# A change to a kernel

A Trainium2 kernel in raw Bass. Each change is traced through the code before it is run; then its result is given, and at the end why.

## The inputs

From the reference program:

~~~python
kernel_name = 'mk_conv_attn_hybrid_d2_conv_nchw384_r4_ec6125'
~~~

The reference program's inputs, by name, type and shape:

~~~text
x: float32 [16, 96, 16, 16]
L0_conv_weight_coord: float32 [1, 4, 2]
L0_conv_radius: float32 [1, 4, 1, 1]
L0_conv_weights: float32 [1, 96, 4]
L1_attn_w_attn: float32 [96, 288]
L1_attn_w_proj: float32 [96, 96]
L1_ffn_W1: float32 [384, 96]
L1_ffn_b1: float32 [384]
L1_ffn_W2: float32 [96, 384]
L1_ffn_b2: float32 [96]
~~~

## The kernel

This version passes the check below. Parts that the changes do not touch are left out, as marked.

~~~python
from contextlib import ExitStack
import numpy as np
import concourse.bass as bass
from concourse import mybir
F32 = mybir.dt.float32
BF16 = mybir.dt.bfloat16
ALU = mybir.AluOpType
ACT = mybir.ActivationFunctionType
AX = mybir.AxisListType
ds = bass.ds
P = 128
B, C, SIDE = 16, 96, 16
T = SIDE * SIDE
NT = T // P
HEADS = 6
HD = C // HEADS
KSIZE = 11
POINTS = 4
PAIRS = B // 2
HID = 4 * C
HC = HID // P
QGROUPS = 5
GB = B // QGROUPS
GT = GB * T
FIRST = 2 * T
SPANS = [slice(0, FIRST), slice(FIRST, GT)]
TILES = [range(0, FIRST // P), range(FIRST // P, GT // P)]
GN_GROUP = 3
W1_ROWS = HID // QGROUPS
W2_ROWS = C // QGROUPS
GN_EPS, LN_EPS, Q_EPS, QB = 1e-5, 1e-5, 1e-5, 128.0
NEG = -1e30
SLOTS = [(0, 0), (0, 1), (0, 2), (1, 0), (1, 1), (2, 0)]
KROWS = len(SLOTS) * HD
GN_COLS = [slice(0, 2), slice(2, 8), slice(8, B)]
X_LOADS = [slice(0, 2), slice(2, 8), slice(8, 12), slice(12, B)]
LN2_COLS = [slice(g * GB * NT, min(g + 2, QGROUPS) * GB * NT) for g in range(0, QGROUPS, 2)]
RING = 6
def shape_constants():
    lin = np.linspace(-1.0, 1.0, KSIZE).astype(np.float32)
    pad = KSIZE // 2
    row = np.arange(P)
    ix, o = row % SIDE, np.arange(SIDE)
    dx = ix[:, None] - o[None] + pad
    gx = np.where((dx >= 0) & (dx < KSIZE), lin[np.clip(dx, 0, KSIZE - 1)], np.float32(1e30))
    gy = []
    for half in range(NT):
        iy = half * (P // SIDE) + row // SIDE
        dy = iy[:, None] - o[None] + pad
        gy.append(np.where((dy >= 0) & (dy < KSIZE), lin[np.clip(KSIZE - 1 - dy, 0, KSIZE - 1)], np.float32(1e30)))
    inv = (1.0 / np.float32(10000.0) ** (np.arange(0, HD, 2, dtype=np.float32) / np.float32(HD))).astype(np.float32)
    ang = np.repeat(np.arange(T, dtype=np.float32)[:, None] * inv[None], 2, axis=1)
    sign = np.where(np.arange(HD) % 2 == 0, -1.0, 1.0).astype(np.float32)
    lay = lambda t: np.tile(t.reshape(NT, P, 1, HD), (1, 1, 2 * HEADS, 1)).transpose(1, 0, 2, 3).reshape(P, -1)
    same = np.zeros((P, C), np.float32)
    c = np.arange(C)
    same[:C] = (c[:, None] // GN_GROUP == c[None] // GN_GROUP)
    parts = [gx, gy[0], gy[1], lay(np.cos(ang)), lay(np.sin(ang) * sign), same]
    return np.ascontiguousarray(np.concatenate([a.astype(np.float32) for a in parts], axis=1))
N_GRID = SIDE + NT * SIDE
N_ROPE = NT * 2 * C
O_COS, O_SIN, O_SAME = N_GRID, N_GRID + N_ROPE, N_GRID + 2 * N_ROPE
N_CONST = O_SAME + C
def build(nc, x, weight_coord, radius, conv_w, w_attn, w_proj, w1, b1, w2, b2, const, out):
    x_v = x.rearrange("b c h w -> c b (h w)")
    out_v = out.rearrange("b c h w -> c b (h w)")
    with ExitStack() as ctx:
        def sb(name, shape, dt=F32):
            return ctx.enter_context(nc.sbuf_tensor(name, shape, dt))
        def sem(name):
            return ctx.enter_context(nc.semaphore(name))
# ... lines 72 to 83 left out
        ident = sb("ident", [P, P])
# ... lines 85 to 90 left out
        gn_st = sb("gn_st", [C, B, 6])
        gn_mv = sb("gn_mv", [C, B, 2])
        gn_tmp = sb("gn_tmp", [C, 3, B])
        gn_mean = sb("gn_mean", [C, B])
# ... lines 95 to 102 left out
        wa = sb("wa", [C, 3 * C])
        wp = sb("wp", [C, C])
        centre = sb("centre", [C, C])
# ... lines 106 to 113 left out
        x_all = stack[0:C, :, :, :, :].rearrange("p r h s n -> p (r h s n)").bitcast(F32)[:, 0:B * T]
        x_all = x_all.rearrange("c (b n) -> c b n", b=B)
# ... lines 116 to 130 left out
        w1_b = sb("w1_b", [C + 1, HID])
        w2_in = sb("w2_in", [C, HID])
        w2_b = sb("w2_b", [P, HC, C])
# ... lines 134 to 156 left out
        bank = ctx.enter_context(nc.psum_tensor("bank", [P, 8, 512], F32))
        s_xall = [sem(f"s_xall{i}") for i in range(4)]
# ... lines 159 to 162 left out
        s_ident = sem("s_ident")
# ... lines 164 to 169 left out
        s_centre = sem("s_centre")
        s_wac = sem("s_wac")
        s_wacopy = sem("s_wacopy")
        s_gshift = sem("s_gshift")
# ... lines 174 to 176 left out
        s_gvar = sem("s_gvar")
# ... lines 178 to 182 left out
        s_gst = sem("s_gst")
        s_gmv = sem("s_gmv")
        s_gps = sem("s_gps")
        s_gnsteps = sem("s_gnsteps")
        s_grstd = sem("s_grstd")
        s_wtr = sem("s_wtr")
        s_wcopy = sem("s_wcopy")
# ... lines 190 to 266 left out
        s_out = sem("s_out")
        s_t2last = sem("s_t2last")
        s_last = sem("s_last")
        s_last_store = sem("s_last_store")
        s_store = [sem(f"s_store{i}") for i in range(2)]
        block = ctx.enter_context(nc.Block())
        def wait(eng, semaphore, count):
            if isinstance(count, int) and count <= 0:
                return
            eng.wait_ge(semaphore, count)
        def run(step, start, last):
            for n in range(start, last):
                step(0, n)
        @block.sync
        def _(sp):
            sp.dma_start(x_all[:, X_LOADS[0], :], x_v[:, X_LOADS[0], :]).then_inc(s_xall[0], 16)
            sp.dma_start(cst[:, 0:N_GRID], const[:, 0:N_GRID]).then_inc(s_small, 16)
            sp.dma_start(cst[:, O_SAME:N_CONST], const[:, O_SAME:N_CONST]).then_inc(s_same, 16)
            for k in range(2):
                sp.dma_start(x_ring[:, k, :, :], x_v[:, 2 * k:2 * k + 2, :]).then_inc(s_xr[k], 16)
            sp.dma_start(x_all[:, X_LOADS[2], :], x_v[:, X_LOADS[2], :]).then_inc(s_xall[2], 16)
            sp.wait_ge(s_ones16, 1)
            sp.dma_start(stack[KROWS:KROWS + 1, :, :, 1, :].rearrange("o r h n -> o (r h) n"), ones16[:]
                         ).then_inc(s_kones, 16)
            sp.dma_start(cst[:, O_COS:O_SAME], const[:, O_COS:O_SAME]).then_inc(s_ropet, 16)
            sp.dma_start(wa[:], w_attn).then_inc(s_weights, 16)
            sp.dma_start(wp[:], w_proj).then_inc(s_weights, 16)
            def load_x(i, n0):
                wait(sp, s_cv, n0 - 1 + 2 * i)
                b = 2 * n0 + 4 * i
                sp.dma_start(x_ring[:, n0 % 2, :, :], x_v[:, ds(b, 2), :]).then_inc(s_xr[n0 % 2], 16)
            with sp.Fori(0, PAIRS // 2 - 1) as i:
                for u in range(2):
                    load_x(i, 2 + u)
            sp.wait_ge(s_xn, PAIRS)
            def stack_image(b):
                slot = b % RING
                sp.wait_ge(s_p0, b + 1)
                sp.wait_ge(s_p1, b + 1)
                sp.wait_ge(s_p2, b + 1)
                wait(sp, s_sk, HEADS * (b - RING + 1))
                for r, (kp, qp) in enumerate(SLOTS):
                    q_part = parts[0:C, ds((b * 6 + qp) * T, T)]
                    src = bass.AP(q_part.tensor, q_part.offset, [q_part.ap[0], [(3 + kp - qp) * T, 2], [1, T]])
                    dst = stack[r * HD:(r + 1) * HD, slot, :, :, :].rearrange("d h s n -> d (h s n)")
                    sp.dma_start(dst, src).then_inc(s_stack[slot], 16)
            def max_row(b):
                slot = b % RING
                sp.wait_ge(s_mtc, b + 1)
                for t in range(NT):
                    sp.dma_start(stack[KROWS:KROWS + 1, slot, :, 0, t * P:(t + 1) * P],
                                 nmax_t[t * HEADS:(t + 1) * HEADS, b % 2, :]).then_inc(s_mrow[slot], 16)
            for b in range(RING):
                stack_image(b)
            max_row(0)
            max_row(1)
            for b in range(2, B):
                max_row(b)
                if b + RING - 2 < B:
                    stack_image(b + RING - 2)
            for g in range(QGROUPS):
                if g == QGROUPS - 1:
                    sp.wait_ge(s_last, 1)
                    sp.dma_start(out_v[:, B - 1, :], last_out).then_inc(s_last_store, 16)
                sp.wait_ge(s_out, 2 * (g + 1))
                sp.dma_start(out_v[:, g * GB:(g + 1) * GB, :],
                             out_ring[:, g % 2, :].rearrange("c (b n) -> c b n", b=GB)).then_inc(s_store[g % 2], 16)
            sp.wait_ge(s_store[0], 16 * 3)
            sp.wait_ge(s_store[1], 16 * 2)
            sp.wait_ge(s_last_store, 16)
        @block.gpsimd
        def _(pool):
# ... lines 339 to 342 left out
            nc.gpsimd.affine_select(out=ident[:], in_=ident[:], compare_op=ALU.not_equal, fill=1.0, base=0,
                                    pattern=[[-1, P]], channel_multiplier=1).then_inc(s_ident, 1)
            nc.gpsimd.affine_select(out=mask[:], in_=mask[:], compare_op=ALU.is_ge, fill=NEG, base=0,
                                    pattern=[[-1, P]], channel_multiplier=1)
# ... lines 347 to 349 left out
            nc.gpsimd.memset(ones[:], 1.0).then_inc(s_setup, 1)
            def gn_rstds(k):
                cols = GN_COLS[k]
                pool.wait_ge(s_gvar, k + 1)
                nc.gpsimd.tensor_tensor(gn_rstd[:, cols], gn_tmp[:, 2, cols], mhalf[0:C, cols],
                                        ALU.pow).then_inc(s_grstd, 1)
            gn_rstds(0)
            nc.gpsimd.memset(v_ring[:], 1.0).then_inc(s_vones, 1)
            gn_rstds(1)
            gn_rstds(2)
            def sines(i, n0, u):
                b = 2 * (n0 + 2 * i) + u
                wait(pool, s_qk, b + 1)
                wait(pool, s_rope, b - 1)
                swapped = qk_ring[:, u, :].rearrange("p (n t) -> p n t", t=2)[:, :, ::-1]
                nc.gpsimd.tensor_tensor(rs_ring[:, u, :].rearrange("p (n t) -> p n t", t=2), swapped,
                                        cst[:, O_SIN:O_SIN + N_ROPE].rearrange("p (n t) -> p n t", t=2),
                                        ALU.mult).then_inc(s_rsin, 1)
            def third(i, n0, u):
                b = 2 * (n0 + 2 * i) + u
                wait(pool, s_p1, b + 1)
                nc.gpsimd.tensor_tensor(parts_v[:, ds(2 * b, 2), 2, :], rest_ring[:, u], parts_v[:, ds(2 * b, 2), 1, :],
                                        ALU.subtract).then_inc(s_p2, 1)
            def ln_rstds(i, n0):
                wait(pool, s_lnvar, n0 + 2 * i + 1)
                nc.gpsimd.tensor_tensor(ln_rstd[:, n0 % 2, :], ln_var[:, n0 % 2, :], mhalf[:, 0:4],
                                        ALU.pow).then_inc(s_lnrstd, 1)
            pool.wait_ge(s_ropet, 16)
            def step_a(i, n0):
                if n0 >= 1:
                    ln_rstds(i, n0 - 1)
                if n0 >= 2:
                    sines(i, n0 - 2, 0)
                if n0 >= 3:
                    third(i, n0 - 3, 1)
                if n0 >= 2:
                    sines(i, n0 - 2, 1)
                    third(i, n0 - 2, 0)
            run(step_a, 0, PAIRS)
            def select(b, hp):
                pool.wait_ge(s_exp, HEADS * b + 2 * (hp + 1))
                v = pt_ring[:, b % 2, 2 * hp:2 * hp + 2, 0:2 * P]
                nc.gpsimd.affine_select(out=v, in_=v, compare_op=ALU.is_ge, fill=0.0, base=0,
                                        pattern=[[0, 2], [0, 2], [1, P]], channel_multiplier=-1).then_inc(s_sel, 1)
# ... lines 394 to 407 left out
            def second_rstd(k):
                cols = LN2_COLS[k]
                pool.wait_ge(s_l2var, k + 1)
                nc.gpsimd.tensor_tensor(ln2_rstd[:, cols], ln2_var[:, cols], mhalf[:, cols],
                                        ALU.pow).then_inc(s_l2rstd, 1)
# ... lines 413 to 434 left out
            def limit_output(g):
                pool.wait_ge(s_sc2, g + 1)
                y = y2_ring[:, g % 2, :]
                nc.gpsimd.tensor_scalar(y, y, lim2[0:C, 1:2], lim2[0:C, 2:3], ALU.min, ALU.max).then_inc(s_clip2, 1)
# ... lines 439 to 445 left out
        @block.scalar
        def _(act):
            act.dma_start(wc_bc[:], weight_coord.rearrange("o p k -> o (p k)").broadcast_to([P, POINTS * 2])).then_inc(s_small, 16)
            act.dma_start(rad_bc[:], radius.rearrange("o p a b -> o (p a b)").broadcast_to([P, POINTS])).then_inc(s_small, 16)
            act.dma_start(cw_in.rearrange("p c k -> p (c k)"),
                          conv_w.rearrange("o c k -> o (c k)").broadcast_to([P, C * POINTS])).then_inc(s_cw, 16)
            act.dma_start(x_all[:, X_LOADS[1], :], x_v[:, X_LOADS[1], :]).then_inc(s_xall[1], 16)
            act.dma_start(x_all[:, X_LOADS[3], :], x_v[:, X_LOADS[3], :]).then_inc(s_xall[3], 16)
            act.dma_start(w1_in[:], w1.rearrange("(c p) k -> p c k", p=P)).then_inc(s_weights, 16)
            act.dma_start(w2_in[:], w2).then_inc(s_weights, 16)
            act.dma_start(w1_b[C:C + 1, :], b1.rearrange("(o c) -> o c", o=1)).then_inc(s_weights, 16)
            act.dma_start(b2_s[:], b2.rearrange("(c o) -> c o", o=1), allow_slow_non_contiguous=True).then_inc(s_weights, 16)
            def normalise(i, n0):
                j, s = n0 + 2 * i, n0 % 2
                wait(act, s_xnt, j - 1)
                for u in range(2):
                    b = 2 * j + u
                    last = nc.scalar.activation(xn_ring[:, s, u, :],
                                                x_all[:, ds(b, 1), :].rearrange("c o n -> c (o n)"), ACT.Identity,
                                                bias=gn_shift[:, ds(b, 1)], scale=gn_rstd[:, ds(b, 1)])
                last.then_inc(s_xn, 1)
            def cone_relu(p):
                act.wait_ge(s_cone, p + 1)
                m = toep[:, p].rearrange("p t y x -> p (t y x)")
                nc.scalar.activation(m, m, ACT.Relu).then_inc(s_toep, 1)
            cone_relu(0)
            act.wait_ge(s_gshift, 1)
            normalise(0, 0)
            cone_relu(1)
            cone_relu(2)
            cone_relu(3)
            act.wait_ge(s_gshift, 2)
            normalise(0, 1)
            act.wait_ge(s_wac, 1)
            nc.scalar.copy(wa[:], bank[0:C, 6, 0:3 * C]).then_inc(s_wacopy, 1)
            act.wait_ge(s_wtr, 1)
            nc.scalar.copy(w1_b[0:C, :], bank[0:C, 5, 0:HID]).then_inc(s_wcopy, 1)
            act.wait_ge(s_wtr, 2)
            nc.scalar.copy(w2_b[:].rearrange("p k c -> p (k c)"), bank[:, 7, 0:HC * C]).then_inc(s_wcopy, 1)
            def qkv_out(i, n0, u):
                b = 2 * (n0 + 2 * i) + u
                wait(act, s_qkv, b + 1)
                wait(act, s_rope, b - 1)
                nc.scalar.copy(qk_ring[:, u, :].rearrange("p (t c) -> p t c", t=NT),
                               bank[:, 5:7, 0:2 * C]).then_inc(s_qk, 1)
                nc.scalar.copy(v_all[:, ds(b, 1), :, :].rearrange("p o t c -> p (o t) c"),
                               bank[:, 5:7, 2 * C:3 * C]).then_inc(s_vc, 1)
            def first_parts(i, n0, u):
                b = 2 * (n0 + 2 * i) + u
                wait(act, s_qkt, b + 1)
                nc.scalar.copy(parts_v[:, ds(2 * b, 2), 0, :],
                               bank[0:C, 7, :].rearrange("c (s n) -> c s n", s=2)).then_inc(s_p0, 1)
            def ln_apply(i, n0):
                q, s = n0 + 2 * i, n0 % 2
                wait(act, s_lnrstd, q + 1)
                wait(act, s_xlt, q - 1)
                for t in range(4):
                    last = nc.scalar.activation(
                        xl_ring[:, s, t, :], tok[:, ds(2 * q + t // 2, 1), t % 2, :].rearrange("p o c -> p (o c)"),
                        ACT.Copy, scale=ln_rstd[:, s, t:t + 1])
                last.then_inc(s_xl, 1)
            def ln_out(i, n0):
                q = n0 + 2 * i
                wait(act, s_xlt, q + 1)
                wait(act, s_qkv, 2 * q - 2)
                nc.scalar.copy(lt_ring[:, n0 % 2, :], bank[0:C, 4, :]).then_inc(s_lt, 1)
            def step_a(i, n0):
                j = n0 + 2 * i
                if n0 >= 2:
                    qkv_out(i, n0 - 2, 1)
                if n0 >= 1:
                    ln_apply(i, n0 - 1)
                if n0 >= 2:
                    first_parts(i, n0 - 2, 0)
                if n0 + 2 < PAIRS and n0 >= 1:
                    normalise(i, n0 + 2)
                if n0 >= 1:
                    ln_out(i, n0 - 1)
                if n0 == 5:
                    act.wait_ge(s_wcen, 2)
                    w1_v, w2_v = w1_b[0:C, 0:QGROUPS * W1_ROWS], w2_b[:, :, 0:QGROUPS * W2_ROWS]
                    nc.scalar.activation(w1_v, w1_v, ACT.Sign)
                    nc.scalar.activation(w2_v, w2_v, ACT.Sign).then_inc(s_wsign, 1)
                act.wait_ge(s_cv, j + 1)
                nc.scalar.copy(tok[:, ds(2 * j, 2), :, :],
                               bank[:, 2 + n0 % 2, 0:NT * 2 * C].rearrange("p (t b c) -> p b t c", t=NT, b=2)
                               ).then_inc(s_tok, 1)
                if n0 >= 2:
                    first_parts(i, n0 - 2, 1)
                if n0 >= 1:
                    qkv_out(i, n0 - 1, 0)
            normalise(0, 2)
            step_a(0, 0)
            act.wait_ge(s_gshift, 3)
            run(step_a, 1, PAIRS)
            def max_out(b):
                act.wait_ge(s_mt, b + 1)
                if b >= 2:
                    act.wait_ge(s_mrow[(b - 2) % RING], 16 * NT * ((b - 2) // RING + 1))
                nc.scalar.copy(nmax_t[:, b % 2, :], bank[0:NT * HEADS, 2 if b < 2 else 5, 3 * P:4 * P]).then_inc(s_mtc, 1)
            def exps(b, hp):
                for h in (2 * hp, 2 * hp + 1):
                    act.wait_ge(s_sk, HEADS * b + h + 1)
                    wait(act, s_pv, b - 1)
                    nc.scalar.activation(pt_ring[:, b % 2, h, :], bank[:, 3 + h % 2, 0:T + P], ACT.Exp,
                                         scale=float(HD) ** -0.5).then_inc(s_exp, 1)
            def norm_out(b):
                act.wait_ge(s_ont, b + 1)
                wait(act, s_proj, b - 1)
                src = bank[0:C, 3:5, 3 * P:4 * P] if b < B - 2 else bank[0:C, 6, 0:T].rearrange("c (t n) -> c t n", t=NT)
                nc.scalar.copy(ot_ring[:, b % 2, :].rearrange("c (t n) -> c t n", t=NT), src).then_inc(s_ontc, 1)
            def values(b):
                nc.scalar.copy(v_ring[:, b % 2, :, :, 0:HD].rearrange("p t h d -> p (t h) d"),
                               v_all[:, b, :, :].rearrange("p t (h d) -> p (t h) d", d=HD)).then_inc(s_v, 1)
            def sums_out(b):
                act.wait_ge(s_pv, b + 1)
                wait(act, s_otr, b - 1)
                nc.scalar.copy(o_ring[:, b % 2, :], bank[0:C, 7, :]).then_inc(s_o, 1)
            def step_b(n):
                exps(n, 0)
# ... lines 566 to 578 left out
            def channel_major(g, part):
                act.wait_ge(s_x2t, 2 * g + part + 1)
                wait(act, s_f1, 2 * HC * (g - 1))
                n = SPANS[part].stop - SPANS[part].start
                nc.scalar.copy(x2t_ring[0:C, g % 2, SPANS[part]], bank[0:C, 7 if g else part, 0:n]).then_inc(s_x2c, 1)
# ... lines 584 to 592 left out
            def output(g, part):
                act.wait_ge(s_f2, 2 * g + part + 1)
                wait(act, s_out, 2 * (g - 1))
                n = SPANS[part].stop - SPANS[part].start
                nc.scalar.activation(y2_ring[:, g % 2, SPANS[part]], bank[0:C, 5 + part, 0:n], ACT.Identity,
                                     bias=b2_s[:, 0:1]).then_inc(s_y2, 1)
# ... lines 599 to 635 left out
            act.wait_ge(s_t2last, 1)
            nc.scalar.copy(last_out, bank[0:C, 2, 0:T]).then_inc(s_last, 1)
            output(QGROUPS - 1, 0)
            output(QGROUPS - 1, 1)
        @block.vector
        def _(dve):
# ... lines 642 to 648 left out
                    at[:, :, k].unsqueeze(2).broadcast_to([P, POINTS, n]), ALU.subtract)
            last.then_inc(s_grid, 1)
            dve.wait_ge(s_rinv, 1)
            nc.vector.tensor_scalar(nrinv[:, 1, :], nrinv[:, 0, :], -1.0, None, ALU.mult).then_inc(s_rinv, 1)
            dve.wait_ge(s_grid, 1)
            nc.vector.tensor_scalar(grid_n[:], grid_t[:], -1.0, None, ALU.mult).then_inc(s_grid, 1)
            def gn_channels(k):
                cols = GN_COLS[k]
                for b in range(cols.start, cols.stop):
                    for k, loaded in enumerate(X_LOADS):
                        if b == loaded.start:
                            dve.wait_ge(s_xall[k], 16)
                    nc.vector.bn_stats(gn_st[:, b, :], x_all[:, b, :]).then_inc(s_gst, 1)
                for b in range(cols.start, cols.stop):
                    dve.wait_ge(s_gst, b + 1)
                    last = nc.vector.bn_aggr(gn_mv[:, b, :], gn_st[:, b, :])
                last.then_inc(s_gmv, 1)
            def gn_means(k):
                cols = GN_COLS[k]
                dve.wait_ge(s_gps, 2 * k + 1)
                nc.vector.tensor_scalar(gn_mean[:, cols], bank[0:C, 4, cols], 1.0 / GN_GROUP, None,
                                        ALU.mult).then_inc(s_gnsteps, 1)
                dve.wait_ge(s_gnsteps, 3 * k + 1)
                nc.vector.tensor_tensor(gn_tmp[:, 0, cols], gn_mv[:, cols, 0], gn_mean[:, cols],
                                        ALU.subtract).then_inc(s_gnsteps, 1)
                dve.wait_ge(s_gnsteps, 3 * k + 2)
                nc.vector.tensor_tensor(gn_tmp[:, 1, cols], gn_tmp[:, 0, cols], gn_tmp[:, 0, cols],
                                        ALU.mult).then_inc(s_gnsteps, 1)
                dve.wait_ge(s_gnsteps, 3 * k + 3)
                nc.vector.tensor_tensor(gn_tmp[:, 0, cols], gn_tmp[:, 1, cols], gn_mv[:, cols, 1],
                                        ALU.add).then_inc(s_gsq, 1)
            def gn_vars(k):
                cols = GN_COLS[k]
                dve.wait_ge(s_gps, 2 * k + 2)
                nc.vector.tensor_scalar(gn_tmp[:, 2, cols], bank[0:C, 4, B + cols.start:B + cols.stop], 1.0 / GN_GROUP,
                                        GN_EPS, ALU.mult, ALU.add).then_inc(s_gvar, 1)
            dve.wait_ge(s_grid, 2)
            nc.vector.tensor_tensor(grid_t[:], grid_t[:], grid_n[:], ALU.max).then_inc(s_grid, 1)
            dve.wait_ge(s_rinv, 2)
            dve.wait_ge(s_grid, 3)
            nc.vector.tensor_tensor(grid_t[:], grid_t[:], nrinv[:, 1, :].unsqueeze(2).broadcast_to(
                [P, POINTS, N_GRID]), ALU.mult).then_inc(s_grid, 1)
            gn_channels(0)
            dve.wait_ge(s_grid, 4)
            nc.vector.tensor_scalar(grid_t[:, :, SIDE:N_GRID], grid_t[:, :, SIDE:N_GRID], 1.0, None,
                                    ALU.add).then_inc(s_grid, 1)
            gn_means(0)
            dve.wait_ge(s_grid, 5)
            def cone(p):
                gx = grid_t[:, p, 0:SIDE].unsqueeze(1).broadcast_to([P, NT * SIDE, SIDE])
                gy = grid_t[:, p, SIDE:N_GRID].unsqueeze(2).broadcast_to([P, NT * SIDE, SIDE])
                nc.vector.tensor_tensor(toep[:, p].rearrange("p t y x -> p (t y) x"), gx, gy,
                                        ALU.add).then_inc(s_cone, 1)
            def gn_shifts(k):
                cols = GN_COLS[k]
                dve.wait_ge(s_grstd, k + 1)
                nc.vector.scalar_tensor_tensor(gn_shift[:, cols], gn_mean[:, cols], -1.0, gn_rstd[:, cols],
                                               ALU.mult, ALU.mult).then_inc(s_gshift, 1)
            def weigh(i, n0):
                j, s = n0 + 2 * i, n0 % 2
                dve.wait_ge(s_xnt, j + 1)
                wait(dve, s_cv, j - 1)
                src = bank[:, s, 0:NT * 2 * C].rearrange("p (k c) -> p k c", c=C)
                for p in range(POINTS):
                    w = cw_bc[:, p, :].unsqueeze(1).broadcast_to([P, NT * 2, C])
                    last = nc.vector.tensor_tensor(xs_ring[:, s, p].rearrange("p t b c -> p (t b) c"), src, w, ALU.mult)
                last.then_inc(s_xs, 1)
# ... lines 716 to 719 left out
            nc.vector.tensor_copy(cw_bc[:], cw_in.rearrange("p c k -> p k c")).then_inc(s_cwt, 1)
            gn_shifts(0)
            cone(2)
            cone(3)
            dve.wait_ge(s_cwt, 1)
            weigh(0, 0)
            gn_channels(1)
            gn_means(1)
            dve.wait_ge(s_ident, 1)
            nc.vector.tensor_scalar(centre[:], ident[0:C, 0:C], -1.0 / C, None, ALU.add).then_inc(s_centre, 1)
            gn_vars(1)
            gn_channels(2)
            gn_shifts(1)
            def cosines(i, n0, u):
                b = 2 * (n0 + 2 * i) + u
                dve.wait_ge(s_qk, b + 1)
                wait(dve, s_rope, b - 1)
                nc.vector.tensor_tensor(rc_ring[:, u, :], qk_ring[:, u, :], cst[:, O_COS:O_COS + N_ROPE],
                                        ALU.mult).then_inc(s_rcos, 1)
# ... lines 739 to 746 left out
            def ln_stats(i, n0):
# ... lines 748 to 757 left out
                dve.wait_ge(s_lnmv, q + 1)
                nc.vector.tensor_scalar(ln_var[:, s, :], ln_mv[:, s, :, 1], LN_EPS, None, ALU.add).then_inc(s_lnvar, 1)
            def rotate(i, n0, u):
                b = 2 * (n0 + 2 * i) + u
# ... lines 762 to 768 left out
            def weight_means():
                dve.wait_ge(s_wps, 1)
                nc.vector.tensor_scalar(w_mean[0:C, 0, :], bank[0:C, 7, 0:QGROUPS], 1.0 / (W1_ROWS * C), None, ALU.mult)
                nc.vector.tensor_scalar(w_mean[:, 1, :], bank[:, 7, QGROUPS:2 * QGROUPS], 1.0 / (W2_ROWS * HID), None,
                                        ALU.mult).then_inc(s_wmean, 1)
            def centre_w1():
                dve.wait_ge(s_wmean, 1)
                v1 = w1_b[0:C, 0:QGROUPS * W1_ROWS].rearrange("c (g r) -> c g r", g=QGROUPS)
                nc.vector.tensor_tensor(v1, v1, w_mean[0:C, 0, :].unsqueeze(2).broadcast_to([C, QGROUPS, W1_ROWS]),
                                        ALU.subtract).then_inc(s_wcen, 1)
            def centre_w2():
                for k in range(HC):
                    v2 = w2_b[:, k, 0:QGROUPS * W2_ROWS].rearrange("p (g r) -> p g r", g=QGROUPS)
                    last = nc.vector.tensor_tensor(
                        v2, v2, w_mean[:, 1, :].unsqueeze(2).broadcast_to([P, QGROUPS, W2_ROWS]), ALU.subtract)
                last.then_inc(s_wcen, 1)
            def step_a(i, n0):
                if n0 >= 1:
                    ln_stats(i, n0 - 1)
                if n0 >= 2:
                    cosines(i, n0 - 2, 0)
                if n0 >= 3:
                    second_parts(i, n0 - 3, 1)
                if n0 >= 2:
                    rotate(i, n0 - 2, 0)
                if n0 == 2:
                    weight_means()
                if n0 + 1 < PAIRS:
                    weigh(i, n0 + 1)
                if n0 >= 2:
                    cosines(i, n0 - 2, 1)
                    second_parts(i, n0 - 2, 0)
                    rotate(i, n0 - 2, 1)
                if n0 == 3:
                    centre_w1()
                if n0 == 4:
                    centre_w2()
                if n0 == 5:
                    nc.vector.memset(w1_b[0:C, QGROUPS * W1_ROWS:HID], 0.0)
                    nc.vector.memset(x2t_ring[C:C + 1, :, :], 1.0)
                    nc.vector.memset(w2_b[:, :, QGROUPS * W2_ROWS:C], 0.0).then_inc(s_wready, 1)
            weigh(0, 1)
            gn_means(2)
            gn_vars(2)
            dve.wait_ge(s_setup, 1)
            nc.vector.tensor_copy(mask16[:], mask[:])
            nc.vector.tensor_copy(ident16[:], ident[:]).then_inc(s_id16, 1)
            gn_shifts(2)
            dve.wait_ge(s_ropet, 16)
            step_a(0, 1)
            dve.wait_ge(s_wcopy, 1)
            nc.vector.tensor_reduce(w_sum[0:C, 0, :], w1_b[0:C, 0:QGROUPS * W1_ROWS].rearrange(
                "c (g r) -> c g r", g=QGROUPS), op=ALU.add, axis=AX.X).then_inc(s_wsum, 1)
            dve.wait_ge(s_wcopy, 2)
            nc.vector.tensor_reduce(w_sum[:, 1, :], w2_b[:, :, 0:QGROUPS * W2_ROWS].rearrange(
                "p k (g r) -> p g k r", g=QGROUPS), op=ALU.add, axis=AX.XY).then_inc(s_wsum, 1)
            run(step_a, 2, PAIRS - 1)
            def maxima(b, g):
                dve.wait_ge(s_sq, HEADS * b + 3 * (g + 1))
                if g == 0:
                    wait(dve, s_mt, b - 1)
                for t in range(NT):
                    first, k = t * P, HEADS * t + 3 * g
                    last = nc.vector.tensor_reduce(nmax[:, b % 2, k:k + 3], bank[:, 0:3, first:first + (t + 1) * P],
                                                   op=ALU.max, axis=AX.X, negate=True)
                last.then_inc(s_max, 1)
            def second_stats(k):
# ... lines 836 to 840 left out
                nc.vector.tensor_tensor(ln2_tmp[:, 1, cols], ln2_st[:, cols, 2], ln2_st[:, cols, 5],
                                        ALU.add).then_inc(s_l2mv, 1)
                dve.wait_ge(s_l2mv, 2 * k + 1)
                nc.vector.tensor_scalar(ln2_mean[:, cols], ln2_mean[:, cols], 0.5, None, ALU.mult)
# ... lines 845 to 848 left out
                nc.vector.tensor_tensor(ln2_var[:, cols], ln2_tmp[:, 1, cols], ln2_tmp[:, 2, cols],
                                        ALU.add).then_inc(s_l2var, 1)
            def normalise_o(b):
                dve.wait_ge(s_otr, b + 1)
# ... lines 853 to 912 left out
            def bounds(rows, shared, gmax, lim, signal, count):
                nc.vector.tensor_scalar(gmax[:, 1:2], shared, Q_EPS, 1.0 / QB, ALU.add, ALU.mult).then_inc(signal[0], 1)
                dve.wait_ge(signal[0], count)
                nc.vector.reciprocal(lim[:, 0:1], gmax[:, 1:2])
                nc.vector.tensor_tensor(lim[:, 1:3], gmax[:, 1:2].broadcast_to([rows, 2]), clip_at[0:rows, :],
                                        ALU.mult).then_inc(signal[1], 1)
# ... lines 919 to 924 left out
            def hidden_partial(g):
                dve.wait_ge(s_am1, g + 1)
                nc.vector.tensor_reduce(gmax1[:, 0:1], amax1[:], op=ALU.max, axis=AX.X).then_inc(s_gm1, 1)
            def hidden_top(g):
                dve.wait_ge(s_row1, g + 1)
                nc.vector.tensor_reduce(top1[:], bank[0:1, 4, T:T + P], op=ALU.max, axis=AX.X).then_inc(s_top1, 1)
            def hidden_bounds(g):
                dve.wait_ge(s_all1, g + 1)
                wait(dve, s_h, 2 * (g - 1))
                bounds(P, bank[:, 4, T:T + 1], gmax1[:, :], lim1[:, g % 2, :], (s_bd1, s_sc1), g + 1)
# ... lines 935 to 966 left out
            def output_max(g, part):
                dve.wait_ge(s_y2, 2 * g + part + 1)
                return nc.vector.tensor_reduce(amax2[0:C, part:part + 1], y2_ring[:, g % 2, SPANS[part]],
                                               op=ALU.max, axis=AX.X, apply_absolute_value=True)
            def output_partial(g):
                dve.wait_ge(s_am2, g + 1)
                nc.vector.tensor_reduce(gmax2[0:C, 0:1], amax2[0:C, :], op=ALU.max, axis=AX.X).then_inc(s_gm2, 1)
            def output_top(g):
                dve.wait_ge(s_row2, g + 1)
                nc.vector.tensor_reduce(top2[:], bank[0:1, 6, 0:C], op=ALU.max, axis=AX.X).then_inc(s_top2, 1)
            def output_bounds(g):
                dve.wait_ge(s_all2, g + 1)
                bounds(C, bank[0:C, 6, 0:1], gmax2[0:C, :], lim2[0:C, :], (s_bd2, s_sc2), g + 1)
            def limit_last(g):
                y = y2_ring[:, g % 2, :]
                dve.wait_ge(s_sc2, g + 1)
                nc.vector.tensor_scalar(y, y, lim2[0:C, 1:2], lim2[0:C, 2:3], ALU.min, ALU.max).then_inc(s_clip2, 1)
# ... lines 984 to 1037 left out
        def _(pe):
            same = cst[0:C, O_SAME:O_SAME + C]
            pe.wait_ge(s_same, 16)
            def gn_mean_sums(k):
                cols = GN_COLS[k]
                pe.wait_ge(s_gmv, k + 1)
                nc.tensor.matmul(bank[0:C, 4, cols], same, gn_mv[:, cols, 0], start=True, stop=True).then_inc(s_gps, 1)
            def gn_var_sums(k):
                cols = GN_COLS[k]
                pe.wait_ge(s_gsq, k + 1)
                nc.tensor.matmul(bank[0:C, 4, B + cols.start:B + cols.stop], same, gn_tmp[:, 0, cols],
                                 start=True, stop=True).then_inc(s_gps, 1)
            gn_mean_sums(0)
            gn_var_sums(0)
            pe.wait_ge(s_ident, 1)
            def transpose_pair(i, n0):
                j, s = n0 + 2 * i, n0 % 2
                pe.wait_ge(s_xn, j + 1)
                wait(pe, s_xs, j - 1)
                for t in range(NT):
                    for u in range(2):
                        k = 2 * t + u
                        last = nc.tensor.transpose(bank[:, s, k * C:(k + 1) * C], xn_ring[:, s, u, t * P:(t + 1) * P],
                                                   ident[0:C, 0:C])
                last.then_inc(s_xnt, 1)
            def convolve(i, n0, t, k):
                s = n0 % 2
                dst = bank[:, 2 + s, t * 2 * C:(t + 1) * 2 * C]
                for p in range(POINTS):
                    w = toep[:, p, k].rearrange("p y x -> p (y x)")[:, t * P:(t + 1) * P]
                    nc.tensor.matmul(dst, w, xs_ring[:, s, p, k].rearrange("p b c -> p (b c)"),
                                     start=(k == 0 and p == 0), stop=False)
                if k == NT - 1:
                    for u in range(2):
                        last = nc.tensor.matmul(dst[:, u * C:(u + 1) * C], x_ring[:, s, u, t * P:(t + 1) * P],
                                                ident[0:C, 0:C], start=False, stop=(u == 1))
                    return last
            def transpose_qk(i, n0, u):
                b = 2 * (n0 + 2 * i) + u
                pe.wait_ge(s_rope, b + 1)
                wait(pe, s_rest, b)
                for side in range(2):
                    for t in range(NT):
                        last = nc.tensor.transpose(bank[0:C, 7, side * T + t * P:side * T + (t + 1) * P],
                                                   qr_ring[:, u, (2 * t + side) * C:(2 * t + side + 1) * C], ident[:])
                last.then_inc(s_qkt, 1)
            def project_qkv(i, n0, u):
                b = 2 * (n0 + 2 * i) + u
                if u == 0:
                    pe.wait_ge(s_lt, n0 + 2 * i + 1)
                wait(pe, s_qk, b)
                wait(pe, s_vc, b)
                for t in range(NT):
                    last = nc.tensor.matmul(bank[:, 5 + t, 0:3 * C],
                                            lt_ring[:, n0 % 2, (2 * u + t) * P:(2 * u + t + 1) * P], wa[:],
                                            start=True, stop=True)
                last.then_inc(s_qkv, 1)
# ... lines 1095 to 1100 left out
            def weight_sums():
                pe.wait_ge(s_setup, 1)
                pe.wait_ge(s_wsum, 2)
                nc.tensor.matmul(bank[0:C, 7, 0:QGROUPS], ones[0:C, 0:C], w_sum[0:C, 0, :], start=True, stop=True)
                nc.tensor.matmul(bank[:, 7, QGROUPS:2 * QGROUPS], ones[:], w_sum[:, 1, :], start=True,
                                 stop=True).then_inc(s_wps, 1)
            def prepare_weights():
                pe.wait_ge(s_weights, 16 * 6)
                pe.wait_ge(s_centre, 1)
                nc.tensor.matmul(bank[0:C, 6, 0:3 * C], centre[:], wa[:], start=True, stop=True).then_inc(s_wac, 1)
                for k in range(HC):
                    last = nc.tensor.transpose(bank[0:C, 5, k * P:(k + 1) * P], w1_in[:, k, :], ident[:])
                last.then_inc(s_wtr, 1)
                for k in range(HC):
                    last = nc.tensor.transpose(bank[:, 7, k * C:(k + 1) * C], w2_in[:, k * P:(k + 1) * P],
                                               ident[0:C, 0:C])
                last.then_inc(s_wtr, 1)
            transpose_pair(0, 0)
            pe.wait_ge(s_toep, POINTS)
            def step_a(i, n0):
                j = n0 + 2 * i
                pe.wait_ge(s_xr[n0 % 2], 16 * (n0 // 2 + i + 1))
                pe.wait_ge(s_xs, j + 1)
                wait(pe, s_tok, j - 1)
                convolve(i, n0, 0, 0)
                if n0 + 1 < PAIRS:
                    transpose_pair(i, n0 + 1)
                if n0 >= 2:
                    project_qkv(i, n0 - 2, 1)
                convolve(i, n0, 0, 1)
                if n0 == 2:
                    weight_sums()
                convolve(i, n0, 1, 0)
                if n0 == 2:
                    pe.wait_ge(s_wmean, 1)
                if n0 >= 2:
                    transpose_qk(i, n0 - 2, 0)
                if n0 >= 1:
                    transpose_ln(i, n0 - 1)
                convolve(i, n0, 1, 1).then_inc(s_cv, 1)
                if n0 >= 2:
                    transpose_qk(i, n0 - 2, 1)
                if n0 >= 1:
                    project_qkv(i, n0 - 1, 0)
            pe.wait_ge(s_xr[0], 16)
            pe.wait_ge(s_xs, 1)
            convolve(0, 0, 0, 0)
            gn_mean_sums(1)
            convolve(0, 0, 0, 1)
            gn_var_sums(1)
            convolve(0, 0, 1, 0)
            convolve(0, 0, 1, 1).then_inc(s_cv, 1)
            transpose_pair(0, 1)
            prepare_weights()
            gn_mean_sums(2)
            pe.wait_ge(s_wacopy, 1)
            pe.wait_ge(s_wcopy, 2)
            gn_var_sums(2)
            run(step_a, 1, PAIRS - 1)
            def scores_q(b, g):
                slot = b % RING
                if g == 0:
                    pe.wait_ge(s_stack[slot], 16 * len(SLOTS) * (b // RING + 1))
                wait(pe, s_max, 2 * b + g)
                for h in range(3 * g, 3 * g + 3):
                    if h == 2 and b in (1, 2):
                        pe.wait_ge(s_mtc, b)
                    for t in range(NT):
                        first, size = t * P, (t + 1) * P
                        nc.tensor.matmul(bank[:, h % 3, first:first + size],
                                         stack[0:KROWS, slot, h, 0, t * P:(t + 1) * P],
                                         stack[0:KROWS, slot, h, 1, 0:size], start=True, stop=False)
                        last = nc.tensor.matmul(bank[:, h % 3, first + t * P:first + size], ident16[:], mask16[:],
                                                start=False, stop=True)
                    last.then_inc(s_sq, 1)
# ... lines 1176 to 1349 left out
            def hidden_row(g):
                pe.wait_ge(s_gm1, g + 1)
                nc.tensor.transpose(bank[0:1, 4, T:T + P], gmax1[:, 0:1], ident[:]).then_inc(s_row1, 1)
            def hidden_all(g):
                pe.wait_ge(s_top1, g + 1)
                nc.tensor.matmul(bank[:, 4, T:T + 1], ones[0:1, :], top1[:], start=True,
                                 stop=True).then_inc(s_all1, 1)
            def output_row(g):
                pe.wait_ge(s_gm2, g + 1)
                nc.tensor.transpose(bank[0:1, 6, 0:C], gmax2[0:C, 0:1], ident[0:C, 0:C]).then_inc(s_row2, 1)
            def output_all(g):
                pe.wait_ge(s_top2, g + 1)
                nc.tensor.matmul(bank[0:C, 6, 0:1], ones[0:1, 0:C], top2[:], start=True,
                                 stop=True).then_inc(s_all2, 1)
# ... lines 1364 to 1431 left out
_INS = ["x", "L0_conv_weight_coord", "L0_conv_radius", "L0_conv_weights", "L1_attn_w_attn", "L1_attn_w_proj",
        "L1_ffn_W1", "L1_ffn_b1", "L1_ffn_W2", "L1_ffn_b2"]
def kernel(**inputs):
# ... lines 1435 to 1440 left out
    for name in _INS:
        a = _np.ascontiguousarray(inputs[name])
        arrays[f"in_{name}"] = a
        args.append(nc.dram_tensor(f"in_{name}", a.shape, _mybir.dt.from_np(a.dtype), kind="ExternalInput").ap())
    table = shape_constants()
    arrays["in_const"] = table
    args.append(nc.dram_tensor("in_const", table.shape, _mybir.dt.float32, kind="ExternalInput").ap())
    args.append(nc.dram_tensor("out_0", (B, C, SIDE, SIDE), _mybir.dt.float32, kind="ExternalOutput").ap())
# ... lines 1449 to 1452 left out
~~~

## The check

Each version is built for the chip and then run in the instruction-level simulator with its race detector on. The run must end, and the outputs must be finite and agree with the reference within bounds. A version can fail by a data race, a semaphore race, a deadlock, NaN or inf, wrong values, a read of memory that it has not written, or a refusal by the build. The simulator fills memory that was never written with NaN and refuses most reads of bytes that still belong to an earlier tile.

## Change 1, to the kernel above

~~~diff
--- before.py
+++ after.py
@@ -32,8 +32,7 @@
 NEG = -1e30
 SLOTS = [(0, 0), (0, 1), (0, 2), (1, 0), (1, 1), (2, 0)]
 KROWS = len(SLOTS) * HD
-GN_COLS = [slice(0, 2), slice(2, 8), slice(8, B)]
-X_LOADS = [slice(0, 2), slice(2, 8), slice(8, 12), slice(12, B)]
+GN_COLS = [slice(0, 4), slice(4, 8), slice(8, B)]
 LN2_COLS = [slice(g * GB * NT, min(g + 2, QGROUPS) * GB * NT) for g in range(0, QGROUPS, 2)]
 RING = 6
 def shape_constants():
@@ -270,6 +269,10 @@
         s_last_store = sem("s_last_store")
         s_store = [sem(f"s_store{i}") for i in range(2)]
         block = ctx.enter_context(nc.Block())
+        def gn_sums(k, moment):
+            first = GN_COLS[k].start + B * moment
+            n = GN_COLS[k].stop - GN_COLS[k].start
+            return bank[0:C, 4, first:first + n] if k < 2 else bank[0:C, 6, 3 * P + first:3 * P + first + n]
         def wait(eng, semaphore, count):
             if isinstance(count, int) and count <= 0:
                 return
@@ -279,12 +282,12 @@
                 step(0, n)
         @block.sync
         def _(sp):
-            sp.dma_start(x_all[:, X_LOADS[0], :], x_v[:, X_LOADS[0], :]).then_inc(s_xall[0], 16)
+            sp.dma_start(x_all[:, 0:4, :], x_v[:, 0:4, :]).then_inc(s_xall[0], 16)
             sp.dma_start(cst[:, 0:N_GRID], const[:, 0:N_GRID]).then_inc(s_small, 16)
             sp.dma_start(cst[:, O_SAME:N_CONST], const[:, O_SAME:N_CONST]).then_inc(s_same, 16)
             for k in range(2):
                 sp.dma_start(x_ring[:, k, :, :], x_v[:, 2 * k:2 * k + 2, :]).then_inc(s_xr[k], 16)
-            sp.dma_start(x_all[:, X_LOADS[2], :], x_v[:, X_LOADS[2], :]).then_inc(s_xall[2], 16)
+            sp.dma_start(x_all[:, 8:12, :], x_v[:, 8:12, :]).then_inc(s_xall[2], 16)
             sp.wait_ge(s_ones16, 1)
             sp.dma_start(stack[KROWS:KROWS + 1, :, :, 1, :].rearrange("o r h n -> o (r h) n"), ones16[:]
                          ).then_inc(s_kones, 16)
@@ -356,7 +359,6 @@
             gn_rstds(0)
             nc.gpsimd.memset(v_ring[:], 1.0).then_inc(s_vones, 1)
             gn_rstds(1)
-            gn_rstds(2)
             def sines(i, n0, u):
                 b = 2 * (n0 + 2 * i) + u
                 wait(pool, s_qk, b + 1)
@@ -378,6 +380,8 @@
             def step_a(i, n0):
                 if n0 >= 1:
                     ln_rstds(i, n0 - 1)
+                if n0 == 1:
+                    gn_rstds(2)
                 if n0 >= 2:
                     sines(i, n0 - 2, 0)
                 if n0 >= 3:
@@ -449,8 +453,8 @@
             act.dma_start(rad_bc[:], radius.rearrange("o p a b -> o (p a b)").broadcast_to([P, POINTS])).then_inc(s_small, 16)
             act.dma_start(cw_in.rearrange("p c k -> p (c k)"),
                           conv_w.rearrange("o c k -> o (c k)").broadcast_to([P, C * POINTS])).then_inc(s_cw, 16)
-            act.dma_start(x_all[:, X_LOADS[1], :], x_v[:, X_LOADS[1], :]).then_inc(s_xall[1], 16)
-            act.dma_start(x_all[:, X_LOADS[3], :], x_v[:, X_LOADS[3], :]).then_inc(s_xall[3], 16)
+            act.dma_start(x_all[:, 4:8, :], x_v[:, 4:8, :]).then_inc(s_xall[1], 16)
+            act.dma_start(x_all[:, 12:16, :], x_v[:, 12:16, :]).then_inc(s_xall[3], 16)
             act.dma_start(w1_in[:], w1.rearrange("(c p) k -> p c k", p=P)).then_inc(s_weights, 16)
             act.dma_start(w2_in[:], w2).then_inc(s_weights, 16)
             act.dma_start(w1_b[C:C + 1, :], b1.rearrange("(o c) -> o c", o=1)).then_inc(s_weights, 16)
@@ -468,20 +472,6 @@
                 act.wait_ge(s_cone, p + 1)
                 m = toep[:, p].rearrange("p t y x -> p (t y x)")
                 nc.scalar.activation(m, m, ACT.Relu).then_inc(s_toep, 1)
-            cone_relu(0)
-            act.wait_ge(s_gshift, 1)
-            normalise(0, 0)
-            cone_relu(1)
-            cone_relu(2)
-            cone_relu(3)
-            act.wait_ge(s_gshift, 2)
-            normalise(0, 1)
-            act.wait_ge(s_wac, 1)
-            nc.scalar.copy(wa[:], bank[0:C, 6, 0:3 * C]).then_inc(s_wacopy, 1)
-            act.wait_ge(s_wtr, 1)
-            nc.scalar.copy(w1_b[0:C, :], bank[0:C, 5, 0:HID]).then_inc(s_wcopy, 1)
-            act.wait_ge(s_wtr, 2)
-            nc.scalar.copy(w2_b[:].rearrange("p k c -> p (k c)"), bank[:, 7, 0:HC * C]).then_inc(s_wcopy, 1)
             def qkv_out(i, n0, u):
                 b = 2 * (n0 + 2 * i) + u
                 wait(act, s_qkv, b + 1)
@@ -517,6 +507,8 @@
                     ln_apply(i, n0 - 1)
                 if n0 >= 2:
                     first_parts(i, n0 - 2, 0)
+                if n0 == 2:
+                    act.wait_ge(s_gshift, 3)
                 if n0 + 2 < PAIRS and n0 >= 1:
                     normalise(i, n0 + 2)
                 if n0 >= 1:
@@ -534,9 +526,22 @@
                     first_parts(i, n0 - 2, 1)
                 if n0 >= 1:
                     qkv_out(i, n0 - 1, 0)
+            cone_relu(0)
+            act.wait_ge(s_gshift, 1)
+            normalise(0, 0)
+            normalise(0, 1)
+            cone_relu(1)
+            cone_relu(2)
+            cone_relu(3)
+            act.wait_ge(s_gshift, 2)
             normalise(0, 2)
             step_a(0, 0)
-            act.wait_ge(s_gshift, 3)
+            act.wait_ge(s_wac, 1)
+            nc.scalar.copy(wa[:], bank[0:C, 6, 0:3 * C]).then_inc(s_wacopy, 1)
+            act.wait_ge(s_wtr, 1)
+            nc.scalar.copy(w1_b[0:C, :], bank[0:C, 5, 0:HID]).then_inc(s_wcopy, 1)
+            act.wait_ge(s_wtr, 2)
+            nc.scalar.copy(w2_b[:].rearrange("p k c -> p (k c)"), bank[:, 7, 0:HC * C]).then_inc(s_wcopy, 1)
             run(step_a, 1, PAIRS)
             def max_out(b):
                 act.wait_ge(s_mt, b + 1)
@@ -652,13 +657,13 @@
             nc.vector.tensor_scalar(nrinv[:, 1, :], nrinv[:, 0, :], -1.0, None, ALU.mult).then_inc(s_rinv, 1)
             dve.wait_ge(s_grid, 1)
             nc.vector.tensor_scalar(grid_n[:], grid_t[:], -1.0, None, ALU.mult).then_inc(s_grid, 1)
+            def gn_stats(batches):
+                for b in batches:
+                    if b % 4 == 0:
+                        dve.wait_ge(s_xall[b // 4], 16)
+                    nc.vector.bn_stats(gn_st[:, b, :], x_all[:, b, :]).then_inc(s_gst, 1)
             def gn_channels(k):
                 cols = GN_COLS[k]
-                for b in range(cols.start, cols.stop):
-                    for k, loaded in enumerate(X_LOADS):
-                        if b == loaded.start:
-                            dve.wait_ge(s_xall[k], 16)
-                    nc.vector.bn_stats(gn_st[:, b, :], x_all[:, b, :]).then_inc(s_gst, 1)
                 for b in range(cols.start, cols.stop):
                     dve.wait_ge(s_gst, b + 1)
                     last = nc.vector.bn_aggr(gn_mv[:, b, :], gn_st[:, b, :])
@@ -666,7 +671,7 @@
             def gn_means(k):
                 cols = GN_COLS[k]
                 dve.wait_ge(s_gps, 2 * k + 1)
-                nc.vector.tensor_scalar(gn_mean[:, cols], bank[0:C, 4, cols], 1.0 / GN_GROUP, None,
+                nc.vector.tensor_scalar(gn_mean[:, cols], gn_sums(k, 0), 1.0 / GN_GROUP, None,
                                         ALU.mult).then_inc(s_gnsteps, 1)
                 dve.wait_ge(s_gnsteps, 3 * k + 1)
                 nc.vector.tensor_tensor(gn_tmp[:, 0, cols], gn_mv[:, cols, 0], gn_mean[:, cols],
@@ -680,7 +685,7 @@
             def gn_vars(k):
                 cols = GN_COLS[k]
                 dve.wait_ge(s_gps, 2 * k + 2)
-                nc.vector.tensor_scalar(gn_tmp[:, 2, cols], bank[0:C, 4, B + cols.start:B + cols.stop], 1.0 / GN_GROUP,
+                nc.vector.tensor_scalar(gn_tmp[:, 2, cols], gn_sums(k, 1), 1.0 / GN_GROUP,
                                         GN_EPS, ALU.mult, ALU.add).then_inc(s_gvar, 1)
             dve.wait_ge(s_grid, 2)
             nc.vector.tensor_tensor(grid_t[:], grid_t[:], grid_n[:], ALU.max).then_inc(s_grid, 1)
@@ -688,6 +693,7 @@
             dve.wait_ge(s_grid, 3)
             nc.vector.tensor_tensor(grid_t[:], grid_t[:], nrinv[:, 1, :].unsqueeze(2).broadcast_to(
                 [P, POINTS, N_GRID]), ALU.mult).then_inc(s_grid, 1)
+            gn_stats(range(0, 4))
             gn_channels(0)
             dve.wait_ge(s_grid, 4)
             nc.vector.tensor_scalar(grid_t[:, :, SIDE:N_GRID], grid_t[:, :, SIDE:N_GRID], 1.0, None,
@@ -723,13 +729,8 @@
             cone(3)
             dve.wait_ge(s_cwt, 1)
             weigh(0, 0)
+            gn_stats(range(4, 8))
             gn_channels(1)
-            gn_means(1)
-            dve.wait_ge(s_ident, 1)
-            nc.vector.tensor_scalar(centre[:], ident[0:C, 0:C], -1.0 / C, None, ALU.add).then_inc(s_centre, 1)
-            gn_vars(1)
-            gn_channels(2)
-            gn_shifts(1)
             def cosines(i, n0, u):
                 b = 2 * (n0 + 2 * i) + u
                 dve.wait_ge(s_qk, b + 1)
@@ -808,20 +809,28 @@
                     nc.vector.memset(x2t_ring[C:C + 1, :, :], 1.0)
                     nc.vector.memset(w2_b[:, :, QGROUPS * W2_ROWS:C], 0.0).then_inc(s_wready, 1)
             weigh(0, 1)
-            gn_means(2)
-            gn_vars(2)
+            gn_means(1)
+            dve.wait_ge(s_ident, 1)
+            nc.vector.tensor_scalar(centre[:], ident[0:C, 0:C], -1.0 / C, None, ALU.add).then_inc(s_centre, 1)
+            gn_vars(1)
+            gn_stats(range(8, 12))
+            gn_shifts(1)
+            gn_stats(range(12, B))
+            gn_channels(2)
             dve.wait_ge(s_setup, 1)
             nc.vector.tensor_copy(mask16[:], mask[:])
             nc.vector.tensor_copy(ident16[:], ident[:]).then_inc(s_id16, 1)
-            gn_shifts(2)
             dve.wait_ge(s_ropet, 16)
             step_a(0, 1)
+            gn_means(2)
+            gn_vars(2)
             dve.wait_ge(s_wcopy, 1)
             nc.vector.tensor_reduce(w_sum[0:C, 0, :], w1_b[0:C, 0:QGROUPS * W1_ROWS].rearrange(
                 "c (g r) -> c g r", g=QGROUPS), op=ALU.add, axis=AX.X).then_inc(s_wsum, 1)
             dve.wait_ge(s_wcopy, 2)
             nc.vector.tensor_reduce(w_sum[:, 1, :], w2_b[:, :, 0:QGROUPS * W2_ROWS].rearrange(
                 "p k (g r) -> p g k r", g=QGROUPS), op=ALU.add, axis=AX.XY).then_inc(s_wsum, 1)
+            gn_shifts(2)
             run(step_a, 2, PAIRS - 1)
             def maxima(b, g):
                 dve.wait_ge(s_sq, HEADS * b + 3 * (g + 1))
@@ -1041,11 +1050,11 @@
             def gn_mean_sums(k):
                 cols = GN_COLS[k]
                 pe.wait_ge(s_gmv, k + 1)
-                nc.tensor.matmul(bank[0:C, 4, cols], same, gn_mv[:, cols, 0], start=True, stop=True).then_inc(s_gps, 1)
+                nc.tensor.matmul(gn_sums(k, 0), same, gn_mv[:, cols, 0], start=True, stop=True).then_inc(s_gps, 1)
             def gn_var_sums(k):
                 cols = GN_COLS[k]
                 pe.wait_ge(s_gsq, k + 1)
-                nc.tensor.matmul(bank[0:C, 4, B + cols.start:B + cols.stop], same, gn_tmp[:, 0, cols],
+                nc.tensor.matmul(gn_sums(k, 1), same, gn_tmp[:, 0, cols],
                                  start=True, stop=True).then_inc(s_gps, 1)
             gn_mean_sums(0)
             gn_var_sums(0)
@@ -1131,6 +1140,9 @@
                 if n0 == 2:
                     weight_sums()
                 convolve(i, n0, 1, 0)
+                if n0 == 1:
+                    pe.wait_ge(s_wacopy, 1)
+                    gn_mean_sums(2)
                 if n0 == 2:
                     pe.wait_ge(s_wmean, 1)
                 if n0 >= 2:
@@ -1140,22 +1152,22 @@
                 convolve(i, n0, 1, 1).then_inc(s_cv, 1)
                 if n0 >= 2:
                     transpose_qk(i, n0 - 2, 1)
+                if n0 == 1:
+                    gn_var_sums(2)
+                    pe.wait_ge(s_wcopy, 2)
+                    pe.wait_ge(s_gvar, 3)
                 if n0 >= 1:
                     project_qkv(i, n0 - 1, 0)
             pe.wait_ge(s_xr[0], 16)
             pe.wait_ge(s_xs, 1)
             convolve(0, 0, 0, 0)
+            transpose_pair(0, 1)
+            convolve(0, 0, 0, 1)
             gn_mean_sums(1)
-            convolve(0, 0, 0, 1)
-            gn_var_sums(1)
             convolve(0, 0, 1, 0)
             convolve(0, 0, 1, 1).then_inc(s_cv, 1)
-            transpose_pair(0, 1)
+            gn_var_sums(1)
             prepare_weights()
-            gn_mean_sums(2)
-            pe.wait_ge(s_wacopy, 1)
-            pe.wait_ge(s_wcopy, 2)
-            gn_var_sums(2)
             run(step_a, 1, PAIRS - 1)
             def scores_q(b, g):
                 slot = b % RING
~~~

### Trace

**1. The hunks, in order.**
- Constants: `GN_COLS` becomes 0:4, 4:8, 8:16, and `X_LOADS` goes.
- `gn_sums(k, moment)`: bank 4 for k<2, bank 6 from column 384 for k=2.
- SP and ACT loads of `x_all`: four batches each, on `s_xall[0..3]`.
- Pool: `gn_rstds(2)` moves into `step_a` at n0=1, after `ln_rstds(0, 0)`.
- ACT: `normalise(0, 1)` follows `normalise(0, 0)`. The wait for `s_gshift` 2 precedes `normalise(0, 2)`. Three weight copies move after `step_a(0, 0)`. The wait for `s_gshift` 3 moves to n0=2.
- DVE: `gn_stats` is split from `gn_channels`. Group 1 follows `weigh(0, 1)`. Group 2's means and variances follow `step_a(0, 1)`, and `gn_shifts(2)` follows the weight sums.
- PE: `transpose_pair(0, 1)` comes earlier, and group 2's matmuls move into `step_a(0, 1)` with waits on `s_wacopy`, `s_wcopy` and `s_gvar`.

**2. Loads and statistics.** SP carries batches 0:4 and 8:12 (`s_xall[0]`, `[2]`), and ACT carries 4:8 and 12:16 (`[1]`, `[3]`). `if b % 4 == 0: dve.wait_ge(s_xall[b // 4], 16)` fires at 0, 4, 8, 12 and selects exactly those. One DMA uses each semaphore, so 16 means all its data landed. The `bn_stats` calls run over 0..3, 4..7, 8..11, 12..15, so `s_gst` reaches 4, 8, 12, 16 in batch order. `gn_channels(2)` waits for 9 through 16 after all have been issued. No batch is skipped or read early.

**3. Columns of `gn_sums`.** k=0 gives bank 4 columns 0:4 and 16:20; k=1 gives 4:8 and 20:24. For k=2, `first` is 8 or 24 and n is 8, giving bank 6 columns 392:400 and 408:416, below 512. The matmul's moving operands `gn_mv[:, cols, 0]` and `gn_tmp[:, 0, cols]` have 8 columns as well. DVE has one PSUM input per instruction, so the operands are legal. PE writers and DVE readers call the same function.

**4. Counts.** PE increments `s_gps` in the order mean0, var0, mean1, var1, mean2, var2: 1 to 6. DVE waits for 2k+1 and 2k+2. `gn_means` adds three to `s_gnsteps`, and its waits 3k+1..3k+3 give 4, 5, 6 for k=1 and 7, 8, 9 for k=2. `s_gvar`, `s_grstd` and `s_gshift` still run 1, 2, 3. Each comes from one engine, so no other increment can satisfy those waits.

**5. Does ACT normalise with values not yet computed?** `normalise(0, 0)` and `(0, 1)` read batches 0..3 after `s_gshift` 1, which now covers columns 0:4. `normalise(0, 2)` reads 4, 5 after `s_gshift` 2, and `normalise(0, 3)` in `step_a(0, 1)` reads 6, 7, also group 1. `normalise(0, 4)` reads 8, 9 at n0=2, behind `act.wait_ge(s_gshift, 3)`. Pool's `gn_rstd` is covered since `gn_shifts` waits for `s_grstd` k+1 first. The last, n0=5, reads 14, 15. Every column is ready.

**6. Are the `xn_ring` slots and banks 0 and 1 safe?** Pair 1 uses slot 1 and bank 1, both new. Pair 2 overwrites slot 0 after `wait(act, s_xnt, j - 1)` = 1; pair 3 overwrites slot 1 after 2. PE's `transpose_pair(0, 2)` writes bank 0 after `s_xs` 1, when `weigh(0, 0)` has read it. `transpose_pair(0, 1)` sits between two matmul groups of bank 2 but writes bank 1, and a zero region is one bank, so the bits of bank 2 survive.

**7. Bank 4 between PE and DVE.** Could `gn_mean_sums(1)` meet DVE's read in `gn_vars(0)`? The call `gn_vars(0)` is in omitted lines. `gn_shifts(0)` waits for `s_grstd` 1, which Pool gives only after `s_gvar` 1, so the read is complete before `gn_channels(1)` raises `s_gmv` to 2. `gn_var_sums(1)` waits for `s_gsq` 2, after the mean read. `transpose_ln` is left out, but in `step_a(0, 1)` it follows `gn_mean_sums(2)`, which waits for `s_gmv` 3. DVE raises that after `gn_shifts(1)` waited for `s_grstd` 2, hence after `gn_vars(1)` finished reading. The bank is free without using any hidden wait.

**8. Bank 6.** `prepare_weights` writes columns 0:288, and ACT copies them and gives `s_wacopy`. PE waits for that before `gn_mean_sums(2)`. DVE reads 392:400 after `s_gps` 5; PE writes 408:416 only after `s_gsq` 3, behind that read through the `s_gnsteps` chain. DVE then reads 408:416 and signals `s_gvar` 3. `project_qkv(0, 0, 0)` writes banks 5 and 6 after

`pe.wait_ge(s_wcopy, 2)`
`pe.wait_ge(s_gvar, 3)`

so both ACT's bank 5 read and DVE's bank 6 read are over. The Trainium skill's PSUM page makes overlap of two engines on one bank and quadrant an error even at disjoint columns; these waits exclude it. Each group 2 matmul is a complete `start=True, stop=True` group, so cleared bits harm no open sum.

**9. Bank 7, bank 5 and the weights.** ACT's copies now follow `step_a(0, 0)`, which needs `s_cv` 1. PE gives it before `prepare_weights` and needs none of these copies for it. The next bank 7 writer is `weight_sums` at n0=2, behind `s_wcopy` 2 waited at n0=1. `project_qkv` reads `wa` after `s_wacopy`. DVE's reductions retain their own `s_wcopy` waits. No premature use remains.

**10. Start-up cycle?** DVE reaches `weigh(0, 0)` after all four cones. PE passes `s_toep` 4 and `s_xs` 1, runs `transpose_pair(0, 1)` with `s_xn` 2, then waits for `s_gmv` 2, given before `weigh(0, 1)`. DVE's `weigh(0, 1)` needs `s_xnt` 2, already issued ahead of that wait. `gn_means(1)` needs `s_gps` 3; PE then wants `s_gsq` 2, then `s_centre`, which DVE gives before `gn_vars(1)`. ACT's `normalise(0, 2)` needs `s_gshift` 2, which needs only `s_gps` 4, from PE. No edge goes backward.

**11. Cycle in `step_a(0, 1)`?** DVE runs `ln_stats(0, 0)` (partly left out; its printed end raises `s_lnvar`) and `weigh(0, 2)`, which needs `s_xnt` 3 and `s_cv` 1. PE gives `s_xnt` 3 before its new waits. Pool does `ln_rstds(0, 0)` before blocking on `s_gvar` 3, so ACT can apply the layer norm and PE can move on to `gn_var_sums(2)`. DVE's `gn_means(2)` needs `s_gps` 5, which precedes `transpose_ln`. Then `s_gps` 6 releases `gn_vars(2)`, `s_gvar` 3 releases Pool and PE, and ACT receives `s_qkv` 1. At n0=2, ACT's `s_gshift` 3 comes from DVE before its own `step_a(0, 2)`. Had Pool's two calls been reversed, a cycle would form; the order as written avoids it.

**12. Middle and last trips.** From n0=3 on no body changes. At n0=2 PE's `transpose_pair(0, 3)` needs `s_xn` 4, given by ACT at n0=1 before its `qkv_out(0, 0, 0)`. ACT's `normalise(0, 4)` gives `s_xn` 5 for PE's n0=3. The arithmetic of each group norm column is unchanged.

**13. Weighing.** No fault was found. The riskiest new access is the use of bank 6 for group 2 beside the weight product and the first projection, closed by `pe.wait_ge(s_wacopy, 1)` and `pe.wait_ge(s_gvar, 3)`. The remaining doubt is in the omitted bodies and a possible unseen use of `X_LOADS`. The forecast is a pass.

Verdict before the run: it passes the check (chance of passing: 90 in 100).

### Result

The version passed the check. It also gave the right result on a Trainium2 chip.

## Why change 1 passed

A near version deadlocked:

~~~text
DeadlockException: Deadlock detected!
simulate(): machine quiescent with 53 timeline(s) still parked — deadlock:
  core 0 I-1450: parked on SemWait { wait: SyncWait { sync_type: semaphore, id: 131, ant_name: Some("s_gps"), wait_mode: sem_ge_imm, wait_value: Some(6), wait_reg: None }, receive_overhead_ns: 7 }
  core 0 I-2381: parked on SemWait { wait: SyncWait { sync_type: semaphore, id: 151, ant_name: Some("s_xl"), wait_mode: sem_ge_imm, wait_value: Some(1), wait_reg: None }, receive_overhead_ns: 29 }
[cut]
~~~

From that version to this one:

~~~diff
--- before.py
+++ after.py
@@ -360,5 +360,4 @@
             nc.gpsimd.memset(v_ring[:], 1.0).then_inc(s_vones, 1)
             gn_rstds(1)
-            gn_rstds(2)
             def sines(i, n0, u):
                 b = 2 * (n0 + 2 * i) + u
@@ -382,4 +381,6 @@
                 if n0 >= 1:
                     ln_rstds(i, n0 - 1)
+                if n0 == 1:
+                    gn_rstds(2)
                 if n0 >= 2:
                     sines(i, n0 - 2, 0)
@@ -507,4 +508,6 @@
                 if n0 >= 2:
                     first_parts(i, n0 - 2, 0)
+                if n0 == 2:
+                    act.wait_ge(s_gshift, 3)
                 if n0 + 2 < PAIRS and n0 >= 1:
                     normalise(i, n0 + 2)
@@ -540,5 +543,4 @@
             act.wait_ge(s_wtr, 2)
             nc.scalar.copy(w2_b[:].rearrange("p k c -> p (k c)"), bank[:, 7, 0:HC * C]).then_inc(s_wcopy, 1)
-            act.wait_ge(s_gshift, 3)
             run(step_a, 1, PAIRS)
             def max_out(b):
~~~

The easiest break is the start-up order in `step_a(0, 1)`. DVE's `gn_vars(2)` waits for `s_gps` 6, which comes from PE's `gn_var_sums(2)`, issued behind `transpose_ln(0, 0)`. That transpose consumes ACT's `ln_apply(0, 0)` output, and `ln_apply` needs Pool's `ln_rstds(0, 0)`.

Two placements keep this acyclic. Pool calls `ln_rstds(i, n0 - 1)` before `gn_rstds(2)`, and ACT meets `act.wait_ge(s_gshift, 3)` only at n0=2, after `ln_apply(0, 0)` at n0=1.

The near version broke both. Pool's `gn_rstds(2)` waited for `s_gvar` 3 before any `ln_rstds`, and ACT waited for `s_gshift` 3 before `run(step_a, 1, PAIRS)`. Each wait needs `gn_vars(2)`, so each alone closes a cycle by the printed order; neither was run singly.

The message shows `s_gps` parked at 6, likely DVE's `gn_vars(2)`, and `s_xl` at 1, likely PE in the left-out `transpose_ln`. The deciding rule comes from the code, with the message confirming it: an in-order queue must not wait for a result that needs its own later instruction.

The trace in hindsight. The forecast was right. Step 11 decided it: Pool's order, `ln_rstds(0, 0)` before the `s_gvar` 3 wait, and ACT's `s_gshift` 3 at n0=2. It named the reversed Pool calls as a cycle but not the equal cycle through an earlier ACT wait.

Step 1 is false in "Group 1 follows `weigh(0, 1)`": `gn_stats(range(4, 8))` and `gn_channels(1)` precede it; its means, variances and shifts follow. Step 10 is false in "needs only `s_gps` 4": `gn_shifts(1)` also waits for `s_grstd` 2 and stands behind `gn_stats(range(8, 12))`, which needs `s_xall[2]` at 16. Step 6 is wrong that `transpose_pair(0, 1)` sits between two matmul groups: `convolve(0, 0, 0, 0)` and `convolve(0, 0, 0, 1)` are the two halves of one open accumulation group in bank 2, which is why the separate bank matters.

Steps 7 and 11 touched left-out bodies, `transpose_ln` and `ln_stats`. The pass settles step 13's doubt about another use of `X_LOADS` in the built code.

To carry over. When group statistics are deferred into a software-pipelined step, follow each engine's new wait back through the producers, and check that none stands behind work which that same engine issues only after the wait.
